# A change to a kernel

A Trainium2 kernel in Tile for eight cores. Each change is traced through the code before it is run; then its result is given, and at the end why.

## The inputs

From the reference program:

~~~python
kernel_name = 'mk_decoder_postln_d1_seqx_r8_c1697f'
~~~

The reference program's inputs, by name, type and shape, before any split over the cores:

~~~text
x: bfloat16 [8, 128, 128]
ctx_1024: bfloat16 [8, 128, 128]
mask_BxS2_ff0: bfloat16 [8, 128]
L0_attn_gate_w: bfloat16 [128, 1, 7]
L0_attn_gate_b: bfloat16 [128]
L0_attn_cand_w: bfloat16 [128, 1, 7]
L0_attn_cand_b: bfloat16 [128]
L0_attn_log_decay: bfloat16 [128]
L0_attn_out_w: bfloat16 [128, 128]
L0_attn_out_b: bfloat16 [128]
L0_attn_norm_w: bfloat16 [128]
L0_xattn_Wq: bfloat16 [128, 128]
L0_xattn_bq: bfloat16 [128]
L0_xattn_Wk: bfloat16 [128, 128]
L0_xattn_bk: bfloat16 [128]
L0_xattn_Wv: bfloat16 [128, 128]
L0_xattn_bv: bfloat16 [128]
L0_xattn_Wp: bfloat16 [128, 128]
L0_xattn_bp: bfloat16 [128]
L0_ffn_router_gate: bfloat16 [8, 128]
L0_ffn_w_gate: bfloat16 [8, 512, 128]
L0_ffn_router_up: bfloat16 [8, 128]
L0_ffn_w_up: bfloat16 [8, 512, 128]
L0_ffn_router_down: bfloat16 [8, 512]
L0_ffn_w_down: bfloat16 [8, 128, 512]
~~~

## The kernel

This version passes the check below.

~~~python
import math
import ml_dtypes
import numpy as np
from concourse import mybir
F32 = mybir.dt.float32
BF = mybir.dt.bfloat16
F16 = mybir.dt.float16
ALU = mybir.AluOpType
ACTF = mybir.ActivationFunctionType
AX = mybir.AxisListType
ET = mybir.EngineType
CAP = 3.3895e38
RMS_EPS = 1.1920929e-07
LN_EPS = 1e-05
C3 = ("core_a", "core_b", "hbm")
def input_shard_spec():
    return {
        "x": (C3, None, None),
        "ctx_1024": (C3, None, None),
        "mask_BxS2_ff0": (C3, None),
    }
def kernel(tc, ins, outs):
    nc = tc.nc
    out = outs[0]
    P = 128
    H = 16
    r = np.arange(P)
    d = r[None, :] - r[:, None]
    parts = [np.where(d > 0, -CAP, CAP), np.where(d < 0, -CAP, CAP), (r[:, None] % 32 // 8 == np.arange(4)[None, :]), (r[:, None] % 32 == np.arange(16)[None, :])]
    cst = nc.inline_tensor(np.concatenate([np.asarray(a, np.float32) for a in parts], axis=1).astype(ml_dtypes.bfloat16), name="consts")
    with tc.sbuf_pool(name="c", bufs=1) as cp, tc.psum_pool(name="ps", bufs=8) as pp:
        def T(name, shape, dt=BF):
            return cp.tile(shape, dt, name=name)
        def PS(shape, dt=F32):
            return pp.tile(shape, dt, name="bank", tag="bank")
        xTp = T("xTp", [P, 160])
        xs_ = T("x_s", [P, P]); ctx = T("ctx", [P, P]); ow = T("ow", [P, P])
        con = T("con", [P, 2 * P + 20]); sel = T("sel", [P, 16], F16); idt = T("idt", [P, 2 * P]); onb = T("onb", [P, P])
        gw = T("gw", [P, 7]); cw = T("cw", [P, 7])
        gbr = T("gbr", [1, P]); cbr = T("cbr", [1, P])
        bvb = T("bvb", [P, P]); bqc = T("bqc", [P, 1]); bqf = T("bqf", [P, 1], F32)
        ldec = T("ldec", [P, 1]); bk = T("bk", [P, 1]); obc = T("obc", [P, 1]); nwc = T("nwc", [P, 1]); bpl = T("bpl", [P, 1])
        wq = T("wq", [P, P]); wk = T("wk", [P, P]); wv = T("wv", [P, P]); wp = T("wp", [P, P])
        mcol = T("mcol", [P, 1]); mrow = T("mrow", [P, P])
        rgu = T("rgu", [16, P]); rdn = T("rdn", [8, 512])
        wg = [T("wg%d" % i, [P, 1024]) for i in range(4)]
        wu = [T("wu%d" % i, [P, 1024]) for i in range(4)]
        wd = [T("wd%d" % i, [P, 4, 512]) for i in range(2)]
        I = {k: v[tuple(slice(None) for _ in v.shape)] for k, v in ins.items()}
        row = lambda a: a.unsqueeze(0)
        col = lambda a: a.unsqueeze(1)
        sp, pool = nc.sync.dma_start, nc.gpsimd.dma_start
        ident = idt[:, 0:P]; cen = idt[:, P:2 * P]
        capq, capk = (con[:, P * i:P * i + P] for i in range(2))
        hm = con[:, 2 * P:2 * P + 4]
        bI = lambda t, n: t.unsqueeze(1).to_broadcast([P, n, P])
        bW = lambda w, lo, n: w[:, lo:lo + n].unsqueeze(2).to_broadcast([P, n, P])
        SC = 1.0 / (8.0 ** 0.5)
        with tc.manual_schedule():
            sp(out=xs_[:], in_=I["x"][0])
            nc.scalar.preload_act_table_set("exp_and_others")
            sp(out=gw[:], in_=I["L0_attn_gate_w"].rearrange("d o k -> d (o k)"))
            sp(out=cw[:], in_=I["L0_attn_cand_w"].rearrange("d o k -> d (o k)"))
            sp(out=ow[:], in_=I["L0_attn_out_w"])
            sp(out=nwc[:], in_=col(I["L0_attn_norm_w"]))
            sp(out=wq[:], in_=I["L0_xattn_Wq"])
            sp(out=obc[:], in_=col(I["L0_attn_out_b"]))
            sp(out=ctx[:], in_=I["ctx_1024"][0])
            sp(out=wk[:], in_=I["L0_xattn_Wk"])
            sp(out=bk[:], in_=col(I["L0_xattn_bk"]))
            sp(out=mcol[:], in_=I["mask_BxS2_ff0"].rearrange("o s -> s o"))
            sp(out=wp[:], in_=I["L0_xattn_Wp"])
            sp(out=rgu[0:8, :], in_=I["L0_ffn_router_gate"])
            sp(out=rgu[8:16, :], in_=I["L0_ffn_router_up"])
            sp(out=bpl[:], in_=col(I["L0_xattn_bp"]))
            sp(out=bqc[:], in_=col(I["L0_xattn_bq"]))
            for i in range(4):
                nc.sync.dma_start_transpose(out=wg[i][:], in_=I["L0_ffn_w_gate"][2 * i:2 * i + 2].rearrange("e i h -> (e i) h"))
            for i in range(4):
                nc.sync.dma_start_transpose(out=wu[i][:], in_=I["L0_ffn_w_up"][2 * i:2 * i + 2].rearrange("e i h -> (e i) h"))
            for i in range(2):
                nc.sync.dma_start_transpose(out=wd[i][:], in_=I["L0_ffn_w_down"][4 * i:4 * i + 4].rearrange("e h i -> (e h) i"))
            nc.vector.memset(onb[:], 1.0)
            nc.gpsimd.affine_select(out=ident, in_=onb[:], pattern=[[1, P]], compare_op=ALU.is_equal, fill=0.0, base=0, channel_multiplier=-1)
            pool(out=gbr[:], in_=row(I["L0_attn_gate_b"]))
            pool(out=cbr[:], in_=row(I["L0_attn_cand_b"]))
            pool(out=con[:], in_=cst[:, :])
            pool(out=ldec[:], in_=col(I["L0_attn_log_decay"]))
            wz = T("wz", [P, 512])
            nc.vector.memset(wz[:], 0.0)
            nc.vector.memset(xTp[:, 0:16], 0.0)
            nc.vector.memset(xTp[:, 144:160], 0.0)
            ones = T("ones", [1, P]); halves = T("halves", [1, P])
            nhalf = T("nhalf", [P, 1], F32); epsq = T("epsq", [P, 1], F32)
            eps = T("eps", [P, 2], F32); epc = T("epc", [P, 2], F16)
            nc.vector.memset(ones[:], 1.0)
            nc.vector.memset(halves[:], 0.5)
            nc.vector.memset(nhalf[:], -0.5)
            nc.vector.memset(epsq[:], LN_EPS)
            nc.vector.memset(eps[:, 0:1], RMS_EPS)
            nc.vector.memset(eps[:, 1:2], LN_EPS)
            e0 = float(np.float16(math.sqrt(P * LN_EPS) * 0.99))
            nc.vector.memset(epc[:, 0:1], e0)
            nc.vector.memset(epc[:, 1:2], math.sqrt(P * LN_EPS - e0 * e0))
            v9 = T("v9", [P, H, 9])
            nc.vector.memset(v9[:, :, 8:9], 1.0)
            id16 = T("id16", [P, P], F16)
            nc.vector.tensor_copy(id16[:], ident)
            nc.vector.tensor_scalar(out=cen, in0=ident, scalar1=-1.0 / P, scalar2=None, op0=ALU.add)
            def warm(n, w_=512):
                w = PS([P, 512])
                for _ in range(n):
                    nc.tensor.matmul(w[:, 0:w_], lhsT=wz[:, 0:P], rhs=wz[:, 0:w_], start=True, stop=True)
            S = [None] * 4; st = [None] * 4
            def qmask(j):
                S[j] = PS([P, 4, P])
                nc.tensor.matmul(S[j][:], lhsT=ident, rhs=bI(cmq[:], 4), start=True, stop=False)
            def kmask(j):
                st[j] = PS([P, 4, P])
                nc.tensor.matmul(st[j][:], lhsT=ident, rhs=bI(cmk[:], 4), start=True, stop=False)
            def rsqrt(dst, src, mul, eps_, between=None):
                t = T(dst.name + "_t", [P, 1], F32)
                nc.scalar.activation(t[:], src, ACTF.Ln, scale=mul, bias=eps_)
                if between:
                    between()
                return nc.scalar.activation(dst[:], t[:], ACTF.Exp, scale=-0.5)
            warm(4)
            xtp = PS([P, P], BF)
            nc.tensor.transpose(xtp[:], xs_[:], ident)
            warm(1)
            gwh = T("gwh", [P, 7]); gwf = T("gwf", [P, 7], F32); cwf = T("cwf", [P, 7], F32); nwf = T("nwf", [P, 2], F32)
            dga = T("dga", [P, 4, P]); dgb = [T("dgb%d" % k, [P, P]) for k in range(3)]
            dca = T("dca", [P, 2, P]); dcb = T("dcb", [P, 4, P]); dcc = T("dcc", [P, P])
            xpT = T("xpT", [P, P], F16)
            owT = T("owT", [P, P]); ctxT = T("ctxT", [P, P]); own = T("own", [P, P], F16); inwc = T("inwc", [P, P], F16)
            xc = T("xc", [P, P], F32); xsq = T("xsq", [P, P], F32); ex2 = T("ex2", [P, 1], F32)
            wqc = T("wqc", [P, P], F16); wqn = T("wqn", [P, P], F16); owq = T("owq", [P, P], F16)
            bks = T("bks", [P, 1], F32); kT = T("kT", [P, P]); owTc = T("owTc", [P, P], F16)
            cmq = T("cmq", [P, P]); cmk = T("cmk", [P, P]); mcf = T("mcf", [P, 1], F32)
            tap = lambda k: xTp[:, 13 + k:13 + k + P]
            xT = xTp[:, 16:144]
            nc.vector.tensor_copy(xTp[:, 16:144], xtp[:])
            nc.vector.tensor_scalar(out=gwf[:], in0=gw[:], scalar1=0.5, scalar2=None, op0=ALU.mult)
            nc.vector.tensor_scalar(out=gwh[:], in0=gw[:], scalar1=0.5, scalar2=None, op0=ALU.mult)
            nc.vector.tensor_tensor(out=dga[:], in0=bI(ident, 4), in1=bW(gwh, 0, 4), op=ALU.mult)
            nc.vector.tensor_copy(cwf[:], cw[:])
            nc.vector.tensor_tensor(out=dca[:], in0=bI(ident, 2), in1=bW(cw, 4, 2), op=ALU.mult)
            nc.vector.tensor_copy(nwf[:, 0:1], nwc[:])
            nc.vector.tensor_copy(nwf[:, 1:2], obc[:])
            nc.vector.tensor_scalar(out=own[:], in0=ow[:], scalar1=nwf[:, 0:1], scalar2=0.5, op0=ALU.mult, op1=ALU.mult)
            nc.vector.tensor_scalar(out=xpT[:], in0=xtp[:], scalar1=nwf[:, 1:2], scalar2=None, op0=ALU.add)
            nc.vector.tensor_scalar(out=inwc[:], in0=cen, scalar1=nwf[:, 0:1], scalar2=None, op0=ALU.mult)
            nc.gpsimd.tensor_tensor(out=dcb[:], in0=bI(ident, 4), in1=bW(cw, 0, 4), op=ALU.mult)
            pool(out=mrow[:], in_=I["mask_BxS2_ff0"].to_broadcast([P, P]))
            pool(out=wv[:], in_=I["L0_xattn_Wv"])
            pool(out=bvb[:], in_=row(I["L0_xattn_bv"]).to_broadcast([P, P]))
            for k in range(3):
                nc.scalar.activation(dgb[k][:], ident, ACTF.Copy, scale=gwf[:, 4 + k:5 + k])
            nc.scalar.activation(dcc[:], ident, ACTF.Copy, scale=cwf[:, 6:7])
            conv = PS([P, 2, P]); xcp = PS([P, P]); trp = PS([P, P], BF); trc = PS([P, P], BF); wcp = PS([P, P]); ocp = PS([P, P])
            nc.tensor.matmul(conv[:, 0, :], lhsT=gbr[:], rhs=halves[:], start=True, stop=False)
            nc.tensor.matmul(conv[:, 1, :], lhsT=cbr[:], rhs=ones[:], start=False, stop=False)
            cv = lambda t, l, k, stop=False: nc.tensor.matmul(conv[:, t, :], lhsT=l, rhs=tap(k), start=False, stop=stop)
            nc.tensor.matmul(xcp[:], lhsT=xT, rhs=cen, start=True, stop=True)
            warm(1)
            cv(0, dgb[0][:], 4)
            cv(0, dgb[1][:], 5)
            for k in range(4):
                cv(0, dga[:, k, :], k)
            cv(0, dgb[2][:], 6)
            for k in range(4):
                cv(1, dcb[:, k, :], k)
            for k in range(2):
                cv(1, dca[:, k, :], 4 + k)
            cv(1, dcc[:], 6, True)
            nc.tensor.transpose(trp[:], ow[:], ident)
            nc.tensor.matmul(wcp[:], lhsT=cen, rhs=wq[:], start=True, stop=True)
            nc.tensor.transpose(trc[:], ctx[:], ident)
            nc.tensor.matmul(ocp[:], lhsT=own[:], rhs=cen, start=True, stop=True)
            decay = T("decay", [P, 1], F32); exe = T("exe", [P, 1], F32)
            nc.scalar.activation(xsq[:], xcp[:], ACTF.Square, accum_out=ex2[:])
            nc.scalar.activation(exe[:], ex2[:], ACTF.Copy, scale=1.0 / P, bias=LN_EPS)
            nc.scalar.activation(decay[:], ldec[:], ACTF.Exp)
            nc.scalar.copy(xc[:], xcp[:])
            th = T("th", [P, 2, P], F32)
            nc.scalar.activation(th[:], conv[:], ACTF.Tanh)
            nc.scalar.preload_act_table_set("natural_log_exp_and_others")
            nc.vector.tensor_scalar(out=owT[:], in0=trp[:], scalar1=0.5, scalar2=None, op0=ALU.mult)
            nc.vector.tensor_copy(wqc[:], wcp[:])
            kp = PS([P, P])
            awx = PS([P, 2, P]); awp = awx[:, 0, :]; xwp = awx[:, 1, :]
            nc.tensor.matmul(awp, lhsT=own[:], rhs=wqc[:], start=True, stop=True)
            nc.tensor.matmul(xwp, lhsT=xT, rhs=wqc[:], start=True, stop=True)
            gated = T("gated", [P, P], F32)
            nc.vector.scalar_tensor_tensor(out=gated[:], in0=th[:, 0, :], scalar=1.0, in1=th[:, 1, :], op0=ALU.add, op1=ALU.mult)
            nc.vector.tensor_copy(owTc[:], ocp[:])
            hT = T("hT", [P, P])
            nc.vector.tensor_tensor_scan(out=hT[:], data0=decay[:].to_broadcast([P, P]), data1=gated[:], initial=0.0, op0=ALU.mult, op1=ALU.add)
            nc.vector.tensor_copy(ctxT[:], trc[:])
            nc.vector.tensor_scalar(out=bks[:], in0=bk[:], scalar1=SC, scalar2=None, op0=ALU.mult)
            nc.vector.tensor_tensor(out=cmq[:], in0=capq, in1=mrow[:], op=ALU.min)
            ya = PS([P, P]); yb = PS([P, P])
            nc.tensor.matmul(ya[:], lhsT=xpT[:], rhs=ident, start=True, stop=False)
            nc.tensor.matmul(yb[:], lhsT=xpT[:], rhs=inwc[:], start=True, stop=False)
            nc.tensor.matmul(ya[:], lhsT=hT[:], rhs=owT[:], start=False, stop=True)
            nc.tensor.matmul(yb[:], lhsT=hT[:], rhs=owTc[:], start=False, stop=True)
            nc.tensor.matmul(kp[:], lhsT=wk[:], rhs=ctxT[:], start=True, stop=True)
            qmask(0)
            qmask(1)
            qmask(2)
            rwp = PS([P, 16 + P], BF); rtp = rwp[:, 0:16]; wpTp = rwp[:, 16:16 + P]
            rT = T("rT", [P, 17]); wpT = T("wpT", [P, P], F32); rc = T("rc", [P, 17], F32)
            nc.tensor.transpose(rtp, rgu[:], ident[0:16, 0:16])
            nc.tensor.transpose(wpTp, wp[:], ident)
            xW = T("xW", [P, P], F16)
            sq = T("sq", [P, P], F32); ss = T("ss", [P, 1], F32); rr = T("rr", [P, 1], F32)
            nc.scalar.activation(sq[:], ya[:], ACTF.Square, accum_out=ss[:])
            rsqrt(rr, ss[:], 1.0 / P, eps[:, 0:1], lambda: nc.scalar.copy(mcf[:], mcol[:]))
            nc.scalar.copy(owq[:], awp)
            nc.scalar.copy(xW[:], xwp)
            ync = T("ync", [P, P], F32)
            scr = T("scr", [P, P], F32); scr2 = T("scr2", [P, P], F32)
            c2 = T("c2", [P, 1], F32); d2 = T("d2", [P, 1], F32)
            nc.vector.scalar_tensor_tensor(out=scr[:], in0=yb[:], scalar=2.0 / P, in1=xc[:], op0=ALU.mult, op1=ALU.mult, accum_out=d2[:])
            nc.vector.tensor_copy(ync[:], yb[:])
            nc.vector.tensor_scalar(out=wqn[:], in0=wqc[:], scalar1=nwf[:, 0:1], scalar2=None, op0=ALU.mult)
            nc.vector.scalar_tensor_tensor(out=scr2[:], in0=yb[:], scalar=1.0 / P, in1=ync[:], op0=ALU.mult, op1=ALU.mult, accum_out=c2[:])
            nc.scalar.copy(rT[:, 0:16], rtp)
            nc.scalar.copy(rT[:, 16:17], bpl[:])
            nc.scalar.copy(wpT[:], wpTp)
            v1 = T("v1", [P, 1], F32); rs1 = T("rs1", [P, 1], F32)
            nc.vector.tensor_scalar(out=cmk[:], in0=capk, scalar1=mcf[:], scalar2=None, op0=ALU.min)
            nc.vector.tensor_scalar(out=v1[:], in0=c2[:], scalar1=rr[:], scalar2=d2[:], op0=ALU.mult, op1=ALU.add)
            nc.vector.tensor_scalar(out=kT[:], in0=kp[:], scalar1=SC, scalar2=bks[:], op0=ALU.mult, op1=ALU.add)
            qw = T("qw", [P, P], F16)
            k16 = T("k16", [P, 4, P])
            nc.gpsimd.tensor_tensor(out=k16[:], in0=bI(kT[:], 4), in1=bW(hm, 0, 4), op=ALU.mult)
            nc.gpsimd.tensor_copy(sel[:], con[:, 2 * P + 4:2 * P + 20])
            pool(out=rdn[:], in_=I["L0_ffn_router_down"])
            rcp = PS([P, 17]); ywp = PS([P, P]); vp = PS([P, P])
            nc.tensor.matmul(ywp[:], lhsT=xpT[:], rhs=wqn[:], start=True, stop=False)
            nc.tensor.matmul(ywp[:], lhsT=hT[:], rhs=owq[:], start=False, stop=True)
            nc.tensor.matmul(rcp[:], lhsT=cen, rhs=rT[:], start=True, stop=True)
            nc.tensor.matmul(vp[:], lhsT=ctxT[:], rhs=wv[:], start=True, stop=True)
            kmask(0)
            kmask(1)
            wrp = PS([P, 16]); wrh = T("wrh", [P, 16], F16); wrl = T("wrl", [P, 16], F16)
            nc.vector.scalar_tensor_tensor(out=qw[:], in0=ywp[:], scalar=rr[:], in1=xW[:], op0=ALU.mult, op1=ALU.add)
            wsum = T("wsum", [P, 1], F32); wpc = T("wpc", [P, P], F16)
            nc.vector.tensor_reduce(out=wsum[:], in_=wp[:], axis=AX.X, op=ALU.add)
            rsqrt(rs1, v1[:], rr[:], exe[:], lambda: nc.scalar.copy(rc[:], rcp[:]))
            nc.scalar.copy(bqf[:], bqc[:])
            nc.scalar.preload_act_table_set("exp_and_others")
            dr = T("dr", [P, P], F16)
            nc.vector.tensor_scalar(out=dr[:], in0=ident, scalar1=rs1[:], scalar2=None, op0=ALU.mult)
            nc.vector.tensor_tensor(out=v9[:, :, 0:8], in0=vp[:].rearrange("p (h c) -> p h c", c=8), in1=bvb[:].rearrange("p (h c) -> p h c", c=8), op=ALU.add)
            nm = [T("nm%d" % j, [P, 4]) for j in range(4)]
            pT = [T("pT%d" % j, [P, 4, P]) for j in range(4)]
            qp = PS([P, P])
            nc.tensor.matmul(qp[:], lhsT=qw[:], rhs=dr[:], start=True, stop=True)
            nc.tensor.matmul(wrp[:], lhsT=wpT[:], rhs=rc[:, 0:16], start=True, stop=True)
            qmask(3)
            qT = T("qT", [P, P])
            nc.vector.tensor_scalar(out=qT[:], in0=qp[:], scalar1=bqf[:], scalar2=None, op0=ALU.add)
            z1 = T("z1", [P, P], F32); x1 = T("x1", [P, P], F16)
            nc.vector.scalar_tensor_tensor(out=z1[:], in0=ync[:], scalar=rr[:], in1=xc[:], op0=ALU.mult, op1=ALU.add)
            nc.vector.tensor_copy(wrh[:], wrp[:])
            nc.vector.tensor_tensor(out=wrl[:], in0=wrp[:], in1=wrh[:], op=ALU.subtract)
            def kq(groups):
                for hh in range(4):
                    for j in groups:
                        g = slice(32 * j, 32 * j + 32)
                        nc.tensor.matmul(st[j][:, hh, :], lhsT=k16[g, hh, :], rhs=qT[g, :], start=False, stop=False)
            def scores(j):
                g = slice(32 * j, 32 * j + 32)
                nc.tensor.matmul(S[j][:], lhsT=qT[g, :], rhs=k16[g, :, :], start=False, stop=True)
            def expo(j):
                for hh in range(4):
                    nc.tensor.matmul(st[j][:, hh, :], lhsT=nm[j][:, hh:hh + 1].to_broadcast([P, P]), rhs=ident, start=False, stop=(hh == 3))
                nc.scalar.activation(pT[j][:], st[j][:], ACTF.Exp)
            rec = T("rec", [P, H], F32); on = T("on", [P, H, 8], F16)
            def attend(j):
                t = av[j // 3]
                for hh in range(4):
                    h = 4 * j + hh
                    nc.tensor.matmul(t[:, h % 12, :], lhsT=pT[j][:, hh, :], rhs=v9[:, h, :], start=True, stop=True)
            def normalise(lo, n, t):
                nc.vector.reciprocal(rec[:, lo:lo + n], t[:, :, 8])
                nc.vector.tensor_tensor(out=on[:, lo:lo + n, :], in0=t[:, :, 0:8], in1=rec[:, lo:lo + n].unsqueeze(2).to_broadcast([P, n, 8]), op=ALU.mult)
            for j in range(4):
                scores(j)
            kmask(2)
            kmask(3)
            kq(range(4))
            for j in range(4):
                nc.vector.tensor_reduce(out=nm[j][:], in_=S[j][:], axis=AX.X, op=ALU.max, negate=True)
            expo(0)
            warm(1)
            expo(1)
            warm(1)
            expo(2)
            warm(1)
            nc.vector.tensor_scalar(out=x1[:], in0=z1[:], scalar1=rs1[:], scalar2=None, op0=ALU.mult)
            nc.vector.scalar_tensor_tensor(out=wpc[:], in0=wsum[:].to_broadcast([P, P]), scalar=-1.0 / P, in1=wp[:], op0=ALU.mult, op1=ALU.add)
            expo(3)
            av = [PS([P, 12, 9]), PS([P, 4, 9])]
            x1Tp = PS([P, P], F16); x1T = T("x1T", [P, P], F16)
            nc.tensor.transpose(x1Tp[:], x1[:], id16[:])
            for j in range(3):
                attend(j)
            normalise(0, 12, av[0])
            pr = lambda a: a.rearrange("f (t i) -> f t i", i=4)
            po = lambda a: a.rearrange("f (i t) -> f t i", i=4)
            nc.scalar.activation(po(x1T[:]), pr(x1Tp[:]), ACTF.Identity, bias=rc[:, 16:17])
            attend(3)
            normalise(12, 4, av[1])
            z2 = PS([P, P + 4]); z2t = PS([P, P]); lg = PS([P, 2, 8]); lgf = lg[:].rearrange("p r e -> p (r e)")
            nc.tensor.matmul(z2[:, 0:P], lhsT=x1T[:], rhs=id16[:], start=True, stop=False)
            nc.tensor.matmul(z2[:, P:P + 2], lhsT=id16[:], rhs=epc[:], start=False, stop=False)
            nc.tensor.matmul(z2t[:], lhsT=id16[:], rhs=x1T[:], start=True, stop=False)
            nc.tensor.matmul(lgf, lhsT=x1T[:], rhs=rT[:, 0:16], start=True, stop=False)
            oTp = PS([P, P], F16); oT = T("oT", [P, P], F16)
            nc.tensor.transpose(oTp[:], on[:].rearrange("p h c -> p (h c)"), id16[:])
            nc.vector.tensor_copy(po(oT[:]), pr(oTp[:]))
            warm(1)
            nc.tensor.matmul(z2[:, 0:P], lhsT=oT[:], rhs=wpc[:], start=False, stop=True)
            nc.tensor.matmul(lgf, lhsT=oT[:], rhs=wrh[:], start=False, stop=False)
            nc.tensor.matmul(lgf, lhsT=oT[:], rhs=wrl[:], start=False, stop=True)
            nc.tensor.matmul(z2t[:], lhsT=wpc[:], rhs=oT[:], start=False, stop=True)
            rtd = PS([P, 32], BF); rTd = T("rTd", [P, 32])
            for c in range(4):
                nc.tensor.transpose(rtd[:, 8 * c:8 * c + 8], rdn[:, c * P:(c + 1) * P], ident[0:8, 0:8])
            warm(4)
            z2h = T("z2h", [P, P], F16)
            sq2 = T("sq2", [P, P + 2], F32); ss2 = T("ss2", [P, 1], F32); rsh = T("rsh", [P, 1], F32)
            nc.scalar.activation(sq2[:], z2[:, 0:P + 2], ACTF.Square, scale=2.0 / math.sqrt(P), accum_out=ss2[:])
            nc.gpsimd.tensor_tensor(out=rsh[:], in0=ss2[:], in1=nhalf[:], op=ALU.pow)
            nc.scalar.copy(z2h[:], z2t[:])
            m8 = T("m8", [P, 2, 8], F32); hs = T("hs", [P, 2, 1], F32); df = T("df", [P, 2, 8], F32)
            tr = T("tr", [P, 2, 8], F32); mk = T("mk", [P, 2, 8], F32); mkr = T("mkr", [P, 2, 8], F32); pm = T("pm", [P, 2, 8], F16)
            for r_ in range(2):
                nc.vector.max(out=m8[:, r_, :], in_=lg[:, r_, :])
            nc.vector.tensor_tensor(out=hs[:], in0=m8[:, :, 0:1], in1=m8[:, :, 1:2], op=ALU.add)
            nc.vector.tensor_tensor(out=mk[:], in0=lg[:], in1=m8[:, :, 1:2].to_broadcast([P, 2, 8]), op=ALU.is_ge)
            nc.vector.scalar_tensor_tensor(out=df[:], in0=lg[:], scalar=2.0, in1=hs[:].to_broadcast([P, 2, 8]), op0=ALU.mult, op1=ALU.subtract)
            nc.scalar.activation(tr[:], df[:], ACTF.Tanh, scale=rsh[:])
            nc.scalar.copy(rTd[:], rtd[:])
            nc.vector.tensor_scalar(out=mkr[:], in0=mk[:], scalar1=rsh[:], scalar2=None, op0=ALU.mult)
            nc.vector.scalar_tensor_tensor(out=pm[:], in0=tr[:], scalar=1.0, in1=mkr[:], op0=ALU.add, op1=ALU.mult)
            every = T("every", [P // 4, 8, 4 * P])
            with tc.collective(replica_groups=[list(range(8))], shared_outs=[every[:]], sems=1) as cc:
                gp = [PS([P, 2, P]) for _ in range(2)]
                tg = T("tg", [P, 4, P], F32); sg = T("sg", [P, 4, P], F32)
                xeT = {}
                def scale(lo, n, cB):
                    x = T("xe%d" % lo, [P, n, P], F16)
                    for q in range(n):
                        xeT[lo + q] = x[:, q, :]
                    nc.vector.tensor_tensor(out=x[:], in0=cB[:], in1=bI(z2h[:], n), op=ALU.mult)
                def expand(lo, n):
                    cB = PS([P, n, P])
                    for q in range(n):
                        i = lo + q
                        nc.tensor.matmul(cB[:, q, :], lhsT=pm[:, i // 8, i % 8:i % 8 + 1].to_broadcast([P, P]), rhs=id16[:], start=True, stop=True)
                    scale(lo, n, cB)
                wsl = lambda w, e, c: w[e // 2][:, (e % 2) * 512 + c * P:(e % 2) * 512 + (c + 1) * P]
                def gate(lo, n):
                    for e in range(lo, lo + n):
                        for c in range(4):
                            nc.tensor.matmul(gp[c // 2][:, c % 2, :], lhsT=wsl(wg, e, c), rhs=xeT[e], start=(e == 0 and c % 2 == 0), stop=(e == 7 and c % 2 == 1))
                for (lo, n) in ((0, 1), (1, 1), (2, 2), (4, 4)):
                    expand(lo, n)
                pmTp = PS([P, P]); pmT = T("pmT", [P, P], F16); pmr = T("pmr", [P, 8, 16], F16)
                nc.scalar.copy(pmr[:], pm[:].rearrange("p r e -> p (r e)").unsqueeze(1).to_broadcast([P, 8, 16]))
                nc.tensor.matmul(pmTp[:], lhsT=pmr[:].rearrange("p k e -> p (k e)"), rhs=id16[:], start=True, stop=True)
                nc.scalar.copy(pmT[:], pmTp[:])
                x2f = T("x2f", [P, P], F32)
                gate(0, 2)
                cBs = [PS([P, 2, P]) for _ in range(4)]
                for q in range(2):
                    for b in range(4):
                        i = 8 + 2 * b + q; g = slice(32 * b, 32 * b + 32)
                        nc.tensor.matmul(cBs[b][:, q, :], lhsT=sel[g, i:i + 1].to_broadcast([32, P]), rhs=pmT[g, :], start=True, stop=True)
                for b in range(4):
                    scale(8 + 2 * b, 2, cBs[b])
                gate(2, 2)
                gate(4, 4)
                nc.vector.tensor_scalar(out=x2f[:], in0=z2[:, 0:P], scalar1=rsh[:], scalar2=2.0, op0=ALU.mult, op1=ALU.mult)
                for b in range(2):
                    h2 = slice(2 * b, 2 * b + 2)
                    nc.scalar.activation(tg[:, h2, :], gp[b][:], ACTF.Tanh, scale=0.5)
                    nc.vector.scalar_tensor_tensor(out=sg[:, h2, :], in0=tg[:, h2, :], scalar=1.0, in1=gp[b][:], op0=ALU.add, op1=ALU.mult)
                nc.scalar.preload_act_table_set("natural_log_exp_and_others")
                it = [T("it%d" % c, [P, P]) for c in range(4)]
                u = [PS([P, P]) for c in range(4)]
                for c in range(4):
                    for e in range(4):
                        nc.tensor.matmul(u[c][:], lhsT=wsl(wu, e, c), rhs=xeT[8 + e], start=(e == 0), stop=False)
                for c in range(4):
                    for e in range(4, 8):
                        nc.tensor.matmul(u[c][:], lhsT=wsl(wu, e, c), rhs=xeT[8 + e], start=False, stop=(e == 7))
                    nc.vector.scalar_tensor_tensor(out=it[c][:], in0=u[c][:], scalar=0.5, in1=sg[:, c, :], op0=ALU.mult, op1=ALU.mult)
                dA = PS([P, 4, P]); dC = PS([P, 2, P]); dB = [PS([P, P]) for _ in range(2)]; lgd = PS([P, 8])
                def downA(c):
                    nc.tensor.matmul(dA[:], lhsT=it[c][:], rhs=wd[0][:, c, :], start=(c == 0), stop=(c == 3))
                for c in range(2):
                    downA(c)
                for c in range(4):
                    nc.tensor.matmul(lgd[:], lhsT=it[c][:], rhs=rTd[:, 8 * c:8 * c + 8], start=(c == 0), stop=(c == 3))
                downA(2)
                downA(3)
                for c in range(4):
                    nc.tensor.matmul(dC[:], lhsT=it[c][:], rhs=wd[1][:, c, 0:256], start=(c == 0), stop=(c == 3))
                for i in range(2):
                    for c in range(4):
                        nc.tensor.matmul(dB[i][:], lhsT=it[c][:], rhs=wd[1][:, c, 256 + P * i:256 + P * i + P], start=(c == 0), stop=(c == 3))
                m8d = T("m8d", [P, 8], F32); nmd = T("nmd", [P, 1], F32); exd = T("exd", [P, 8], F32); pd = T("pd", [P, 8], F32)
                nc.vector.tensor_reduce(out=nmd[:], in_=lgd[:], axis=AX.X, op=ALU.max, negate=True)
                nc.vector.max(out=m8d[:], in_=lgd[:])
                nc.scalar.activation(exd[:], lgd[:], ACTF.Exp, bias=nmd[:])
                sd = T("sd", [P, 1], F32); nv = T("nv", [P, 1], F32)
                nc.vector.scalar_tensor_tensor(out=pd[:], in0=lgd[:], scalar=m8d[:, 1:2], in1=exd[:], op0=ALU.is_ge, op1=ALU.mult, accum_out=sd[:])
                ep3 = T("ep3", [P, 1], F32); x2s = T("x2s", [P, P], F16)
                nc.gpsimd.tensor_tensor(out=x2s[:], in0=x2f[:], in1=sd[:].to_broadcast([P, P]), op=ALU.mult)
                nc.gpsimd.tensor_tensor(out=nv[:], in0=sd[:], in1=epsq[:], op=ALU.mult)
                nc.gpsimd.tensor_tensor(out=ep3[:], in0=nv[:], in1=sd[:], op=ALU.mult)
                ddA = T("ddA", [P, 4, P]); ddC = [T("ddC%d" % e, [P, P]) for e in range(2)]; ddB = [T("ddB%d" % e, [P, P]) for e in range(2)]
                z3 = PS([P, P])
                nc.vector.tensor_tensor(out=ddA[:], in0=dA[:], in1=pd[:, 0:4].unsqueeze(2).to_broadcast([P, 4, P]), op=ALU.mult)
                for e in range(2):
                    nc.scalar.activation(ddC[e][:], dC[:, e, :], ACTF.Copy, scale=pd[:, 4 + e:5 + e])
                nc.scalar.activation(ddB[0][:], dB[0][:], ACTF.Copy, scale=pd[:, 6:7])
                nc.vector.tensor_scalar(out=ddB[1][:], in0=dB[1][:], scalar1=pd[:, 7:8], scalar2=None, op0=ALU.mult)
                nc.tensor.matmul(z3[:], lhsT=id16[:], rhs=x2s[:], start=True, stop=False)
                nc.tensor.matmul(z3[:], lhsT=ident, rhs=ddC[0][:], start=False, stop=False)
                for e in range(4):
                    nc.tensor.matmul(z3[:], lhsT=ident, rhs=ddA[:, e, :], start=False, stop=False)
                nc.tensor.matmul(z3[:], lhsT=ident, rhs=ddC[1][:], start=False, stop=False)
                for e in range(2):
                    nc.tensor.matmul(z3[:], lhsT=ident, rhs=ddB[e][:], start=False, stop=(e == 1))
                st3 = T("st3", [P, 6], F32); mv3 = T("mv3", [P, 2], F32); rs3 = T("rs3", [P, 1], F32)
                nc.vector.bn_stats(out=st3[:], in_=z3[:])
                nc.vector.bn_aggr(out=mv3[:], in_=st3[:])
                rsqrt(rs3, mv3[:, 1:2], 1.0, ep3[:])
                o = T("o", [P, P]); zc = T("zc", [P, P], F32)
                nc.vector.tensor_scalar(out=zc[:], in0=z3[:], scalar1=mv3[:, 0:1], scalar2=None, op0=ALU.subtract)
                nc.vector.tensor_scalar(out=o[:], in0=zc[:], scalar1=rs3[:], scalar2=None, op0=ALU.mult)
                (recv,) = cc.sems
                for i in range(4):
                    cc.remote_dma_broadcast_einops(every[:, :, P * i:P * i + P], o[32 * i:32 * i + 32, :], remote_sem=recv, repeat="R p f -> S p R f")
                cc.wait_inc(recv, 64, acquire=[every[:]])
        nc.sync.dma_start(out=out.rearrange("b (t i) d -> t b (i d)", i=4), in_=every[:])
~~~

## The check

Each version is built for the chip and then run in the instruction-level simulator with its race detector on. The run must end, and the outputs must be finite and agree with the reference within bounds. A version can fail by a data race, a semaphore race, a deadlock, NaN or inf, wrong values, a read of memory that it has not written, or a refusal by the build. The simulator fills memory that was never written with NaN and refuses most reads of bytes that still belong to an earlier tile. Tile gives a tile its slot at its first write; tiles of one tag take their slots in the order in which the code first writes them, while other ready work may be reordered; a deadlock over slots is found when the kernel is built. The race detector takes semaphore waits and drains, with what follows from them, as order. Queue order serves between TensorE's matmuls and transposes, except in the row-tile case below; on another engine it does not order a compute instruction's write after an earlier compute instruction's read, whatever the distance. It also counts as data races, when nothing orders them, two engines on one PSUM bank and 32-partition quadrant, reads included; two matmuls from different row tiles of one tiling mode into one bank and quadrant; and two Pool instructions in which different Q7 cores both read or both write the same 16 partitions, the cores being counted from each operand's start partition. A wait on an engine's compute instruction covers its earlier compute instructions. Most reads of SBUF or PSUM bytes last written under another tensor's name are refused, padding included.

## Change 1, to the kernel above

~~~diff
--- before.py
+++ after.py
@@ -37,7 +37,7 @@
         xs_ = T("x_s", [P, P]); ctx = T("ctx", [P, P]); ow = T("ow", [P, P])
         con = T("con", [P, 2 * P + 20]); sel = T("sel", [P, 16], F16); idt = T("idt", [P, 2 * P]); onb = T("onb", [P, P])
         gw = T("gw", [P, 7]); cw = T("cw", [P, 7])
-        gbr = T("gbr", [1, P]); cbr = T("cbr", [1, P])
+        gbc = T("gbc", [P, 1]); cbc = T("cbc", [P, 1]); gcb = T("gcb", [P, 2], F32)
         bvb = T("bvb", [P, P]); bqc = T("bqc", [P, 1]); bqf = T("bqf", [P, 1], F32)
         ldec = T("ldec", [P, 1]); bk = T("bk", [P, 1]); obc = T("obc", [P, 1]); nwc = T("nwc", [P, 1]); bpl = T("bpl", [P, 1])
         wq = T("wq", [P, P]); wk = T("wk", [P, P]); wv = T("wv", [P, P]); wp = T("wp", [P, P])
@@ -68,10 +68,10 @@
             sp(out=ctx[:], in_=I["ctx_1024"][0])
             sp(out=wk[:], in_=I["L0_xattn_Wk"])
             sp(out=bk[:], in_=col(I["L0_xattn_bk"]))
+            sp(out=rgu[0:8, :], in_=I["L0_ffn_router_gate"])
+            sp(out=rgu[8:16, :], in_=I["L0_ffn_router_up"])
             sp(out=mcol[:], in_=I["mask_BxS2_ff0"].rearrange("o s -> s o"))
             sp(out=wp[:], in_=I["L0_xattn_Wp"])
-            sp(out=rgu[0:8, :], in_=I["L0_ffn_router_gate"])
-            sp(out=rgu[8:16, :], in_=I["L0_ffn_router_up"])
             sp(out=bpl[:], in_=col(I["L0_xattn_bp"]))
             sp(out=bqc[:], in_=col(I["L0_xattn_bq"]))
             for i in range(4):
@@ -82,19 +82,16 @@
                 nc.sync.dma_start_transpose(out=wd[i][:], in_=I["L0_ffn_w_down"][4 * i:4 * i + 4].rearrange("e h i -> (e h) i"))
             nc.vector.memset(onb[:], 1.0)
             nc.gpsimd.affine_select(out=ident, in_=onb[:], pattern=[[1, P]], compare_op=ALU.is_equal, fill=0.0, base=0, channel_multiplier=-1)
-            pool(out=gbr[:], in_=row(I["L0_attn_gate_b"]))
-            pool(out=cbr[:], in_=row(I["L0_attn_cand_b"]))
+            pool(out=gbc[:], in_=col(I["L0_attn_gate_b"]))
+            pool(out=cbc[:], in_=col(I["L0_attn_cand_b"]))
             pool(out=con[:], in_=cst[:, :])
             pool(out=ldec[:], in_=col(I["L0_attn_log_decay"]))
             wz = T("wz", [P, 512])
             nc.vector.memset(wz[:], 0.0)
             nc.vector.memset(xTp[:, 0:16], 0.0)
             nc.vector.memset(xTp[:, 144:160], 0.0)
-            ones = T("ones", [1, P]); halves = T("halves", [1, P])
             nhalf = T("nhalf", [P, 1], F32); epsq = T("epsq", [P, 1], F32)
             eps = T("eps", [P, 2], F32); epc = T("epc", [P, 2], F16)
-            nc.vector.memset(ones[:], 1.0)
-            nc.vector.memset(halves[:], 0.5)
             nc.vector.memset(nhalf[:], -0.5)
             nc.vector.memset(epsq[:], LN_EPS)
             nc.vector.memset(eps[:, 0:1], RMS_EPS)
@@ -124,11 +121,11 @@
                 if between:
                     between()
                 return nc.scalar.activation(dst[:], t[:], ACTF.Exp, scale=-0.5)
-            warm(4)
+            warm(3)
             xtp = PS([P, P], BF)
             nc.tensor.transpose(xtp[:], xs_[:], ident)
             warm(1)
-            gwh = T("gwh", [P, 7]); gwf = T("gwf", [P, 7], F32); cwf = T("cwf", [P, 7], F32); nwf = T("nwf", [P, 2], F32)
+            gwf = T("gwf", [P, 7], F32); cwf = T("cwf", [P, 7], F32); nwf = T("nwf", [P, 2], F32)
             dga = T("dga", [P, 4, P]); dgb = [T("dgb%d" % k, [P, P]) for k in range(3)]
             dca = T("dca", [P, 2, P]); dcb = T("dcb", [P, 4, P]); dcc = T("dcc", [P, P])
             xpT = T("xpT", [P, P], F16)
@@ -140,15 +137,16 @@
             tap = lambda k: xTp[:, 13 + k:13 + k + P]
             xT = xTp[:, 16:144]
             nc.vector.tensor_copy(xTp[:, 16:144], xtp[:])
-            nc.vector.tensor_scalar(out=gwf[:], in0=gw[:], scalar1=0.5, scalar2=None, op0=ALU.mult)
-            nc.vector.tensor_scalar(out=gwh[:], in0=gw[:], scalar1=0.5, scalar2=None, op0=ALU.mult)
-            nc.vector.tensor_tensor(out=dga[:], in0=bI(ident, 4), in1=bW(gwh, 0, 4), op=ALU.mult)
+            nc.vector.tensor_copy(gwf[:], gw[:])
+            nc.vector.tensor_tensor(out=dga[:], in0=bI(ident, 4), in1=bW(gw, 0, 4), op=ALU.mult)
             nc.vector.tensor_copy(cwf[:], cw[:])
             nc.vector.tensor_tensor(out=dca[:], in0=bI(ident, 2), in1=bW(cw, 4, 2), op=ALU.mult)
             nc.vector.tensor_copy(nwf[:, 0:1], nwc[:])
             nc.vector.tensor_copy(nwf[:, 1:2], obc[:])
             nc.vector.tensor_scalar(out=own[:], in0=ow[:], scalar1=nwf[:, 0:1], scalar2=0.5, op0=ALU.mult, op1=ALU.mult)
             nc.vector.tensor_scalar(out=xpT[:], in0=xtp[:], scalar1=nwf[:, 1:2], scalar2=None, op0=ALU.add)
+            nc.vector.tensor_scalar(out=gcb[:, 0:1], in0=gbc[:], scalar1=0.5, scalar2=None, op0=ALU.mult)
+            nc.vector.tensor_copy(gcb[:, 1:2], cbc[:])
             nc.vector.tensor_scalar(out=inwc[:], in0=cen, scalar1=nwf[:, 0:1], scalar2=None, op0=ALU.mult)
             nc.gpsimd.tensor_tensor(out=dcb[:], in0=bI(ident, 4), in1=bW(cw, 0, 4), op=ALU.mult)
             pool(out=mrow[:], in_=I["mask_BxS2_ff0"].to_broadcast([P, P]))
@@ -157,72 +155,66 @@
             for k in range(3):
                 nc.scalar.activation(dgb[k][:], ident, ACTF.Copy, scale=gwf[:, 4 + k:5 + k])
             nc.scalar.activation(dcc[:], ident, ACTF.Copy, scale=cwf[:, 6:7])
-            conv = PS([P, 2, P]); xcp = PS([P, P]); trp = PS([P, P], BF); trc = PS([P, P], BF); wcp = PS([P, P]); ocp = PS([P, P])
-            nc.tensor.matmul(conv[:, 0, :], lhsT=gbr[:], rhs=halves[:], start=True, stop=False)
-            nc.tensor.matmul(conv[:, 1, :], lhsT=cbr[:], rhs=ones[:], start=False, stop=False)
-            cv = lambda t, l, k, stop=False: nc.tensor.matmul(conv[:, t, :], lhsT=l, rhs=tap(k), start=False, stop=stop)
+            conv = [PS([P, P]) for _ in range(2)]
+            xcp = PS([P, P]); trp = PS([P, P], BF); trc = PS([P, P], BF); wcp = PS([P, P]); ocp = PS([P, P])
             nc.tensor.matmul(xcp[:], lhsT=xT, rhs=cen, start=True, stop=True)
             warm(1)
-            cv(0, dgb[0][:], 4)
-            cv(0, dgb[1][:], 5)
-            for k in range(4):
-                cv(0, dga[:, k, :], k)
-            cv(0, dgb[2][:], 6)
-            for k in range(4):
-                cv(1, dcb[:, k, :], k)
-            for k in range(2):
-                cv(1, dca[:, k, :], 4 + k)
-            cv(1, dcc[:], 6, True)
+            def taps(t, ls):
+                for n, (l, k) in enumerate(ls):
+                    nc.tensor.matmul(conv[t][:], lhsT=l, rhs=tap(k), start=(n == 0), stop=(n == 6))
+            taps(0, [(dgb[0][:], 4)] + [(dga[:, k, :], k) for k in range(4)] + [(dgb[1][:], 5), (dgb[2][:], 6)])
+            taps(1, [(dca[:, k, :], 4 + k) for k in range(2)] + [(dcb[:, k, :], k) for k in range(4)] + [(dcc[:], 6)])
             nc.tensor.transpose(trp[:], ow[:], ident)
+            nc.tensor.matmul(ocp[:], lhsT=own[:], rhs=cen, start=True, stop=True)
             nc.tensor.matmul(wcp[:], lhsT=cen, rhs=wq[:], start=True, stop=True)
             nc.tensor.transpose(trc[:], ctx[:], ident)
-            nc.tensor.matmul(ocp[:], lhsT=own[:], rhs=cen, start=True, stop=True)
             decay = T("decay", [P, 1], F32); exe = T("exe", [P, 1], F32)
             nc.scalar.activation(xsq[:], xcp[:], ACTF.Square, accum_out=ex2[:])
             nc.scalar.activation(exe[:], ex2[:], ACTF.Copy, scale=1.0 / P, bias=LN_EPS)
             nc.scalar.activation(decay[:], ldec[:], ACTF.Exp)
             nc.scalar.copy(xc[:], xcp[:])
             th = T("th", [P, 2, P], F32)
-            nc.scalar.activation(th[:], conv[:], ACTF.Tanh)
+            nc.scalar.activation(th[:, 0, :], conv[0][:], ACTF.Tanh, scale=0.5, bias=gcb[:, 0:1])
+            nc.scalar.activation(th[:, 1, :], conv[1][:], ACTF.Tanh, bias=gcb[:, 1:2])
             nc.scalar.preload_act_table_set("natural_log_exp_and_others")
             nc.vector.tensor_scalar(out=owT[:], in0=trp[:], scalar1=0.5, scalar2=None, op0=ALU.mult)
-            nc.vector.tensor_copy(wqc[:], wcp[:])
             kp = PS([P, P])
             awx = PS([P, 2, P]); awp = awx[:, 0, :]; xwp = awx[:, 1, :]
-            nc.tensor.matmul(awp, lhsT=own[:], rhs=wqc[:], start=True, stop=True)
-            nc.tensor.matmul(xwp, lhsT=xT, rhs=wqc[:], start=True, stop=True)
+            nc.vector.tensor_copy(owTc[:], ocp[:])
             gated = T("gated", [P, P], F32)
             nc.vector.scalar_tensor_tensor(out=gated[:], in0=th[:, 0, :], scalar=1.0, in1=th[:, 1, :], op0=ALU.add, op1=ALU.mult)
-            nc.vector.tensor_copy(owTc[:], ocp[:])
             hT = T("hT", [P, P])
             nc.vector.tensor_tensor_scan(out=hT[:], data0=decay[:].to_broadcast([P, P]), data1=gated[:], initial=0.0, op0=ALU.mult, op1=ALU.add)
+            nc.vector.tensor_copy(wqc[:], wcp[:])
             nc.vector.tensor_copy(ctxT[:], trc[:])
-            nc.vector.tensor_scalar(out=bks[:], in0=bk[:], scalar1=SC, scalar2=None, op0=ALU.mult)
-            nc.vector.tensor_tensor(out=cmq[:], in0=capq, in1=mrow[:], op=ALU.min)
             ya = PS([P, P]); yb = PS([P, P])
             nc.tensor.matmul(ya[:], lhsT=xpT[:], rhs=ident, start=True, stop=False)
             nc.tensor.matmul(yb[:], lhsT=xpT[:], rhs=inwc[:], start=True, stop=False)
             nc.tensor.matmul(ya[:], lhsT=hT[:], rhs=owT[:], start=False, stop=True)
             nc.tensor.matmul(yb[:], lhsT=hT[:], rhs=owTc[:], start=False, stop=True)
+            nc.tensor.matmul(awp, lhsT=own[:], rhs=wqc[:], start=True, stop=True)
+            nc.tensor.matmul(xwp, lhsT=xT, rhs=wqc[:], start=True, stop=True)
+            ync = T("ync", [P, P], F32)
+            scr = T("scr", [P, P], F32); scr2 = T("scr2", [P, P], F32)
+            c2 = T("c2", [P, 1], F32); d2 = T("d2", [P, 1], F32)
+            nc.vector.scalar_tensor_tensor(out=scr[:], in0=yb[:], scalar=2.0 / P, in1=xc[:], op0=ALU.mult, op1=ALU.mult, accum_out=d2[:])
+            nc.vector.tensor_copy(ync[:], yb[:])
+            nc.vector.tensor_tensor(out=cmq[:], in0=capq, in1=mrow[:], op=ALU.min)
+            nc.vector.tensor_scalar(out=bks[:], in0=bk[:], scalar1=SC, scalar2=None, op0=ALU.mult)
             nc.tensor.matmul(kp[:], lhsT=wk[:], rhs=ctxT[:], start=True, stop=True)
             qmask(0)
-            qmask(1)
-            qmask(2)
             rwp = PS([P, 16 + P], BF); rtp = rwp[:, 0:16]; wpTp = rwp[:, 16:16 + P]
             rT = T("rT", [P, 17]); wpT = T("wpT", [P, P], F32); rc = T("rc", [P, 17], F32)
             nc.tensor.transpose(rtp, rgu[:], ident[0:16, 0:16])
+            qmask(1)
             nc.tensor.transpose(wpTp, wp[:], ident)
+            qmask(2)
             xW = T("xW", [P, P], F16)
             sq = T("sq", [P, P], F32); ss = T("ss", [P, 1], F32); rr = T("rr", [P, 1], F32)
             nc.scalar.activation(sq[:], ya[:], ACTF.Square, accum_out=ss[:])
             rsqrt(rr, ss[:], 1.0 / P, eps[:, 0:1], lambda: nc.scalar.copy(mcf[:], mcol[:]))
             nc.scalar.copy(owq[:], awp)
             nc.scalar.copy(xW[:], xwp)
-            ync = T("ync", [P, P], F32)
-            scr = T("scr", [P, P], F32); scr2 = T("scr2", [P, P], F32)
-            c2 = T("c2", [P, 1], F32); d2 = T("d2", [P, 1], F32)
-            nc.vector.scalar_tensor_tensor(out=scr[:], in0=yb[:], scalar=2.0 / P, in1=xc[:], op0=ALU.mult, op1=ALU.mult, accum_out=d2[:])
-            nc.vector.tensor_copy(ync[:], yb[:])
             nc.vector.tensor_scalar(out=wqn[:], in0=wqc[:], scalar1=nwf[:, 0:1], scalar2=None, op0=ALU.mult)
             nc.vector.scalar_tensor_tensor(out=scr2[:], in0=yb[:], scalar=1.0 / P, in1=ync[:], op0=ALU.mult, op1=ALU.mult, accum_out=c2[:])
             nc.scalar.copy(rT[:, 0:16], rtp)
~~~

### Trace

1. The hunks, in order.
- Tiles: `gbr`, `cbr` `[1, P]` go; `gbc`, `cbc` `[P, 1]` BF and `gcb` `[P, 2]` F32 come.
- Sync queue: the two `rgu` loads move ahead of `mcol` and `wp`.
- Pool queue: the two bias loads become columns. `ones`, `halves` and their memsets go.
- `warm(4)` becomes `warm(3)`, and `gwh` goes.
- `gwf` becomes an unscaled copy of `gw`, `dga` multiplies by `gw`, and two writes fill `gcb`.
- `conv` becomes two banks of tag `bank`, the bias matmuls go, and `taps` replaces `cv`. The `ocp` matmul moves before `wcp` and `trc`.
- Tanh is split in two, with scale and bias operands.
- Vector: `owTc` moves before `gated`, `wqc` after `hT`. `scr` and `ync` move up, and `cmq` and `bks` follow them.
- PE: `awp`/`xwp` move after `ya`/`yb`. `qmask(1)` and `qmask(2)` interleave with the two transposes into `rwp`.

2. Are removed names still used? `gbr`, `cbr`, `ones` and `halves` occurred only in the two bias matmuls, now gone. `gwh` fed only `dga`, now `bW(gw, 0, 4)`. `onb` is a different tile and remains. `row` is still defined for `bvb`. No dangling name remains.

3. Are the bias loads legal? `pool(out=gbc[:], in_=col(...))` makes a `[128, 1]` view of a vector of P elements, the shape used for `ldec` on the same queue. The destination is BF. The inputs are loaded into BF tiles through the sync queue, and the Trainium skill (DMA: Bandwidth & Descriptors) allows a cast only from GpSimd, so the sources are bf16 and no cast arises here either. The tile takes P partitions by one element, and the source supplies exactly that.

4. Who writes `gcb` before ScalarE reads it? `tensor_scalar(out=gcb[:, 0:1], in0=gbc[:], scalar1=0.5 ...)` writes column 0 and `tensor_copy(gcb[:, 1:2], cbc[:])` column 1. Both precede the Tanh lines in the code, so Tile records the read-after-write on this tile and inserts the waits. Could VectorE stall for ever on the `gbc` load? The Pool queue in front of that load has only `affine_select`, which needs `onb`, the first Vector memset. No cycle.

5. Is the gate value preserved? Before, the matmul `lhsT=gbr` `[1, P]`, `rhs=halves` `[1, P]` added 0.5·gb[channel] to every time column, and the taps carried 0.5·gw. Output partition = lhsT column = channel, since the diagonals are channel by channel and `tap(k)` is channel by time. Now the sum is unscaled and the activation computes tanh(0.5·sum + 0.5·gb), following `func(scale * in + bias)`. Equal. The candidate was sum + cb with halves replaced by ones; now it is tanh(sum + cb) with scale 1. Equal. The partition of `gcb` is the channel too.

6. Are all taps covered once? For t=0 the list is (dgb0,4), (dga0,0), (dga1,1), (dga2,2), (dga3,3), (dgb1,5), (dgb2,6): seven entries, n=0..6. For t=1: (dca0,4), (dca1,5), (dcb0,0) to (dcb3,3), (dcc,6): seven. `dgb[k]` scales by `gwf[:, 4+k]`, matching taps 4, 5, 6; `dcc` uses `cwf[:, 6:7]`. The first has `start=(n == 0)`, the last `stop=(n == 6)`. Does a start on one group clear the other? The Trainium skill (PSUM — Partial Sum Buffer) says `first_mm` clears only the output's bank and quadrants; the two groups now have separate banks, so the previous trick of `start=False` on the second half is no longer needed.

7. Do the eight slots suffice around the convolution? First writes on PE: w, xtp, w, xcp, w, conv0, conv1, trp; that is eight even if nothing is freed. Next ocp, wcp and trc: three warm tiles need only PE, and `xtp` is released by the `xpT` Vector op, which waits on no later matmul. Unreleased at trc: xcp, conv0, conv1, trp, ocp, wcp, trc = 7. `ya` takes the eighth.
`yb` needs one more: `xcp` is freed by `xsq` and `xc` on ScalarE, which precede Tanh and depend on `xcp` and `ldec` only. `awx` then needs another; `owT` frees trp from matmuls already issued. No cycle.

8. Next group: does the new order of `wqc` and `cmq` close a loop? Vector order is `owT`, `owTc`, `gated`, `hT`, `wqc`, `ctxT`, `scr`, `ync`, `cmq`, `bks`. PE order is ya/yb first halves, ya/yb with `hT`, awp, xwp, kp, qmask(0). `hT` needs Tanh, which needs both convs, earlier on PE. `awp` needs `wqc`, whose source `wcp` was issued earlier. `scr` needs finished `yb`, which precedes awp on PE and does not need `scr`. `cmq` follows `ync`; qmask(0) waits for it, and nothing in front of `cmq` waits for qmask. Acyclic.

9. Slots through S2: ya, yb, awx, kp, S0, rwp, S1, S2 are exactly 8, provided xcp, convs, trp, ocp, wcp and trc are out. Their last readers end at `ctxT`, reached before `cmq`. Then `ywp` is first written next. It needs a slot: `ya` is freed by `sq` on ScalarE, which needs only ya. `rcp`, `vp`, st0, st1 need four of yb (`scr2`), awx (`xW`), kp (`kT`) and rwp (`wpT`); all four readers come from matmuls already issued. The live set is then S0-S2, ywp, rcp, vp, st0, st1 = 8, as in the untouched code following it.

10. `rwp` holds two BF transposes in one bank with `qmask(1)` between them. Can that harm either? qmask(1) writes `S[1]`, another live tile and so another bank. The second transpose clears has_written bits but not data, so `rtp` columns 0-15 stay; `wpTp` is 128 elements starting at byte 32, an aligned even run. ScalarE copies `rtp` and `wpTp` while PE could write the same bank; bank-level dependencies in Tile order these, since both transposes precede the copies. Closed.

11. Is any row-tile conflict added? The K=1 matmuls into conv are gone. The K=16 transpose shares its bank only with a K=128 transpose; the former sits on row tile 0 of a smaller tiling and the latter is the full array, not two row tiles of one mode. Its order relative to the previous occupant of the slot comes through that occupant's reader.

12. PSUM collisions: ScalarE reads `ya` and `awx` while VectorE reads `yb`; these are distinct banks. The two Tanh halves go to disjoint parts of SBUF `th`, and `gated` waits for both. `xc` is written before Tanh on ScalarE, and the moved `scr` reads it after `hT`, with its dependency recorded.

13. Remaining moves. `ync`, `scr`, `c2`, `d2` are declared before their first use, and `scr2` still follows `ync`. `wqn` reads `wqc`, written earlier. The `rgu` loads still precede its transpose and the crossbar transposes stay on one queue. Tanh stays under `exp_and_others`; the next preload follows both. The new Vector operands all start at partition 0, so no quadrant pairing arises.

14. Weighing. No fault was found on any line. The riskiest new access is ScalarE reading `gcb` as Tanh bias over the two new convolution banks; the two Vector writes of `gcb` ahead of it close the first part, and `start=(n == 0)` on each separate bank the second. The slot pressure at S2 reaches eight exactly and is relieved by `sq`. The forecast is a pass.

Verdict before the run: it passes the check (chance of passing: 94 in 100).

### Result

The version passed the check.

## Why change 1 passed

A near version read memory that it had not written, or went out of bounds:

~~~text
concourse.bass_interp.WorkerFailure: Worker process crashed during simulation: 1 (exit code 1), 2 (exit code 1), 3 (exit code 1), 4 (exit code 1), 5 (exit code 1), 6 (exit code 1), 7 (exit code 1), 8 (exit code 1)
Worker 1 raised RuntimeError: Attempt to read data for sbuf tensor cmq_225 (id: 76) accessed memory that's uninitialized
(The other workers' errors are in this exception's `raised`, and on stderr.)
~~~

From that version to this one:

~~~diff
--- before.py
+++ after.py
@@ -195,4 +195,11 @@
             nc.tensor.matmul(awp, lhsT=own[:], rhs=wqc[:], start=True, stop=True)
             nc.tensor.matmul(xwp, lhsT=xT, rhs=wqc[:], start=True, stop=True)
+            ync = T("ync", [P, P], F32)
+            scr = T("scr", [P, P], F32); scr2 = T("scr2", [P, P], F32)
+            c2 = T("c2", [P, 1], F32); d2 = T("d2", [P, 1], F32)
+            nc.vector.scalar_tensor_tensor(out=scr[:], in0=yb[:], scalar=2.0 / P, in1=xc[:], op0=ALU.mult, op1=ALU.mult, accum_out=d2[:])
+            nc.vector.tensor_copy(ync[:], yb[:])
+            nc.vector.tensor_tensor(out=cmq[:], in0=capq, in1=mrow[:], op=ALU.min)
+            nc.vector.tensor_scalar(out=bks[:], in0=bk[:], scalar1=SC, scalar2=None, op0=ALU.mult)
             nc.tensor.matmul(kp[:], lhsT=wk[:], rhs=ctxT[:], start=True, stop=True)
             qmask(0)
@@ -209,11 +216,4 @@
             nc.scalar.copy(owq[:], awp)
             nc.scalar.copy(xW[:], xwp)
-            ync = T("ync", [P, P], F32)
-            scr = T("scr", [P, P], F32); scr2 = T("scr2", [P, P], F32)
-            c2 = T("c2", [P, 1], F32); d2 = T("d2", [P, 1], F32)
-            nc.vector.scalar_tensor_tensor(out=scr[:], in0=yb[:], scalar=2.0 / P, in1=xc[:], op0=ALU.mult, op1=ALU.mult, accum_out=d2[:])
-            nc.vector.tensor_copy(ync[:], yb[:])
-            nc.vector.tensor_tensor(out=cmq[:], in0=capq, in1=mrow[:], op=ALU.min)
-            nc.vector.tensor_scalar(out=bks[:], in0=bk[:], scalar1=SC, scalar2=None, op0=ALU.mult)
             nc.vector.tensor_scalar(out=wqn[:], in0=wqc[:], scalar1=nwf[:, 0:1], scalar2=None, op0=ALU.mult)
             nc.vector.scalar_tensor_tensor(out=scr2[:], in0=yb[:], scalar=1.0 / P, in1=ync[:], op0=ALU.mult, op1=ALU.mult, accum_out=c2[:])
~~~

The easiest place to break was the write of `cmq`. The change moves `nc.vector.tensor_tensor(out=cmq[:], in0=capq, in1=mrow[:], op=ALU.min)` from before the `ya`/`yb` matmuls to after them. `qmask` reads that tile on TensorE through `rhs=bI(cmq[:], 4)`. In this version the write still stands before `nc.tensor.matmul(kp[:], ...)` and before `qmask(0)`, `qmask(1)` and `qmask(2)`, so each of these reads gets a wait on it.

The near version writes `cmq` only after all three calls and after the ScalarE copies `owq` and `xW`. Its run reports that a read of `cmq_225` "accessed memory that's uninitialized". The first reader in code order is the matmul of `qmask(0)`; the message gives no instruction, so that is the likely one.

The deciding rule is that dependencies follow the order in which the code states the accesses: a read stated before the only write gets no wait for it. The code and the message together show this. The other lines moved with it break no such order in either version: `scr` and `ync` follow finished `yb` and precede `scr2`, and `bks` precedes `kT`. The message names none of them.

On a chip. No chip run of this version is shown, and a pass in the simulator leaves that open.

The trace in hindsight. The forecast was right. Step 8 decided it: its "qmask(0) waits for it", said of `cmq`, is the fact the near version lacks. It was asked as a question about a loop, though, and no step asks outright who writes `cmq` before its first read; step 14 names `gcb` as the riskiest access instead.

Recounted, step 6 has seven taps in each list, and step 9 has eight banks through `S[2]` and eight again at `st[1]`. Step 3 infers that the sources are bf16, which the printed list of inputs shows too, and on the Pool queue a cast would be allowed as well. The pass settles the slot doubts of steps 7 and 9, since a deadlock over slots is found when the kernel is built, and, for the simulator, the shared bank of steps 10 and 11.

To carry over. When a change moves the write of a tile later in Tile code, find the first reader of that tile on any engine, including readers inside helpers such as `qmask`, and check that the write is still stated before that call.
